# A change to a kernel

A Trainium2 kernel in raw Bass. Each change is traced through the code before it is run; then its result is given, and at the end why.

## The kernel

This version passes the check below. Parts that the changes do not touch are left out, as marked.

~~~python
from contextlib import ExitStack
import concourse.bass as bass
from concourse import mybir
def gat_stack_kernel(nc, x, edges, W1, a_src1, a_dst1, b1, W2, a_src2, a_dst2, b2,
                     W3, a_src3, a_dst3, b3, out):
    fp32, bf16 = mybir.dt.float32, mybir.dt.bfloat16
    i32, u8 = mybir.dt.int32, mybir.dt.uint8
    ALU, ACT, AX = mybir.AluOpType, mybir.ActivationFunctionType, mybir.AxisListType
    MAX_OVER_PARTITIONS = bass.bass_isa.ReduceOp.max
    N, D = x.shape
    E = edges.shape[0]
    H1 = W1.shape[1]
    KH = H1 // 128
    P = 125
    T = N // P
    WQ = 5
    NW = N // WQ
    WC = T * WQ
    WG = NW // P
    TW = P // WQ
    SLOTS = 256
    REAL = SLOTS - WQ
    KC = SLOTS // 128
    EP = E // P
    SAMPLE = 25
    NS = EP // SAMPLE
    CAP = 254
    CT = 5
    NC = T // CT
    CD = CT * P
    CW = CD // WQ
    RING = 5
    HW = D + 1
    AW = D + 2
    EX = EP + T
    U = 10
    EPS, SLOPE = 1e-5, 0.2
    SPAN_LIMIT = 110.0
    MAGIC = 12582912.0
    assert T * P == N and NW * WQ == N and WG * P == NW and EP * P == E and NS * SAMPLE == EP
    assert EX % U == 0 and WC == P
    x_v = x.rearrange("(t p) f -> p t f", p=P)
    out_v = out.rearrange("(t p) f -> p t f", p=P)
    rest_d = nc.dram_tensor("count_rest", (P, T, N), fp32).ap()
    ctx = ExitStack()
    with ctx:
        def sb(name, shape, dt=fp32):
            return ctx.enter_context(nc.sbuf_tensor(name, shape, dt))
        def sem(name):
            return ctx.enter_context(nc.semaphore(name))
        C = sb("C", [P, NW * WC], u8)
        C4 = C[:, :].rearrange("p (w t q) -> p w t q", t=T, q=WQ)
        xr = sb("xr", [P, T, D])
        hA = sb("hA", [P, T, HW])
        hB = sb("hB", [128, T * HW])
        hB3 = hB[0:P, :].rearrange("p (t f) -> p t f", f=HW)
        iota_t = hB[:, 0:P * TW * KC // 2].bitcast(bf16).rearrange("p (c n) -> p c n", c=P)
        scratch = sb("scratch", [128, 2 * P * TW * KC])
        edge_sb = sb("edge_sb", [P, EP, 2], i32)
        gathered = sb("gathered", [P, WG, SLOTS * 2], i32)
        gath4 = gathered[:, :, :].rearrange("p g (e c) -> p g e c", c=2)
        key_lo = sb("key_lo", [128, NW, KC], bf16)
        key_col = sb("key_col", [128, NW, KC], bf16)
        ident = sb("ident", [128, 128])
        w1 = sb("w1", [D, H1])
        w1T = sb("w1T", [128, KH, D])
        w1v = sb("w1v", [D, 2])
# ... lines 68 to 94 left out
        neghalf = sb("neghalf", [P, T])
        ab = [sb(f"ab{L}", [P, T, 2]) for L in range(3)]
# ... lines 97 to 119 left out
        featT0 = sb("featT0", [D, CT * P])
        sc_b = scratch[:, :].bitcast(bf16)
        win_dst = hA[:, :, :].rearrange("p t f -> p (t f)")[:, 0:NW]
        before = sc_b[0:P, 0:NS * NW].rearrange("p (k w) -> p k w", k=NS)
        NSL = WG * SLOTS
        def slot_plane(i):
            return scratch[0:P, i * NSL:(i + 1) * NSL].rearrange("p (g e) -> p g e", g=WG)
        k_hi, k_lo, k_dl, k_ok, k_in = (slot_plane(i) for i in range(5))
        OH = P * TW * KC
# ... lines 129 to 131 left out
        g_at = 6 * EX
        g_iota = scratch[0:P, g_at:g_at + WQ * WC]
        g_plane = scratch[0:P, g_at + 640:g_at + 640 + WQ * WC]
        g_hot = scratch[0:P, g_at + 1280:g_at + 1280 + U * 3 * P].bitcast(bf16).rearrange(
            "p (u k c) -> p u k c", u=U, k=6)
        ringA = [scratch[0:P, i * CD:(i + 1) * CD] for i in range(RING)]
        ringB = [scratch[0:P, (RING + i) * CD:(RING + i + 1) * CD] for i in range(RING)]
        at = 2 * RING * CD
        top_a = scratch[0:P, at:at + CD]
        rest_sb = scratch[0:P, at + CD:at + 2 * CD]
# ... lines 142 to 149 left out
        at += CD
        h1T = scratch[:, at:at + KH * CD].rearrange("p (k n) -> p k n", k=KH)
        assert at + KH * CD <= 2 * OH and g_at + 1280 + U * 3 * P <= 2 * OH and NS * NW <= 4 * OH
        ps = ctx.enter_context(nc.psum_tensor("ps", [128, 8 * 512], fp32))
        def tiles(at, n=CT, width=P, rows=P):
            return ps[0:rows, at:at + 128 * n].rearrange("p (t c) -> p t c", c=128)[:, :, 0:width]
        def acc_at(t):
            return 512 * (t // 3) + HW * (t % 3)
        ROWU, ROWV, WORK = 1024, 1024 + 128 * CT, 2560
        def new_at(t):
            return WORK + 512 * (t // 3) + AW * (t % 3)
        acc3 = [ps[0:P, 0:3 * HW].rearrange("p (t f) -> p t f", f=HW),
                ps[0:P, 512:512 + 2 * HW].rearrange("p (t f) -> p t f", f=HW)]
        new3 = [ps[0:P, WORK:WORK + 3 * AW].rearrange("p (t f) -> p t f", f=AW),
                ps[0:P, WORK + 512:WORK + 512 + 2 * AW].rearrange("p (t f) -> p t f", f=AW)]
        PREP, VEC, AB0, CNT, COV = 2560, 2048, 3200, 3584, 3648
        HALF = [(0, (TW + 1) // 2, 0), ((TW + 1) // 2, TW, 2048)]
        edges_in = sem("edges_in")
        x_in = sem("x_in")
        weights_in = sem("weights_in")
        consts = sem("consts")
        dve_consts = sem("dve_consts")
        samples_ok = sem("samples_ok")
        before_ok = sem("before_ok")
        before_sum = sem("before_sum")
        start_lin = sem("start_lin")
        starts_ok = sem("starts_ok")
        gather_in = sem("gather_in")
        keys_lin = sem("keys_lin")
        keys_ok = sem("keys_ok")
        covered_sum = sem("covered_sum")
        flag_ok = sem("flag_ok")
        keys_T = sem("keys_T")
        keys_sb = sem("keys_sb")
        prep_T = sem("prep_T")
        prep_sb = sem("prep_sb")
        prep_v = sem("prep_v")
        prep_done = sem("prep_done")
        hots_ok = sem("hots_ok")
        half_ok = [sem("half0_ok"), sem("half1_ok")]
        half_out = [sem("half0_out"), sem("half1_out")]
        ones_col = sem("ones_col")
        gen_lin = sem("gen_lin")
# ... lines 193 to 203 left out
        ln_ready = sem("ln_ready")
        g0_ready = sem("g0_ready")
        g0_T = sem("g0_T")
        g0_sb = sem("g0_sb")
        ab0_ps = sem("ab0_ps")
        ab_ready = sem("ab_ready")
        ext_lin = sem("ext_lin")
        prep_lin = sem("prep_lin")
# ... lines 212 to 226 left out
        p_ready = sem("p_ready")
        pe_done = sem("pe_done")
        top_done = sem("top_done")
        top_T = sem("top_T")
# ... lines 231 to 236 left out
        feat_sb = sem("feat_sb")
        h1_ps = sem("h1_ps")
        h1_sb = sem("h1_sb")
        new_ps = sem("new_ps")
        new_sb = sem("new_sb")
        res_lin = sem("res_lin")
        x2_ready = sem("x2_ready")
        g_ready = sem("g_ready")
        y_ready = sem("y_ready")
        out_done = sem("out_done")
        rest_in = sem("rest_in")
        rest_e = sem("rest_e")
        rest_mx = sem("rest_mx")
        rest_p = sem("rest_p")
        rest_pe = sem("rest_pe")
        N_WEIGHTS, N_CONSTS = 15, 7
        TOPS_IN = [17, 12, 16]
        TOP_PE = [18, 13, 17]
        M_AT = [(19, 20, 20, 21), (15, 16, 17, 18), (18, 19, 20, 21)]
        ROWS_PE = [22, 20, 22]
        Z_AT = (4, 5, 6)
        STATS = (11, 12)
        POST_PE = [(8, 11, 14), (16, None, 20), (None, None, None)]
        POST_ACT = [(13, 16, 19), (18, 21, 24), (None, None, None)]
        LAYERS = 3
        h_of = [hA[:, :, :], hB3, hA[:, :, :]]
        new_of = [hB3, hA[:, :, :], None]
        def step_no(L, c, s):
            return (L * NC + c) * T + s
        block = ctx.enter_context(nc.Block())
        @block.sync
        def _(sp):
# ... lines 269 to 273 left out
            for k in range(KH):
                sp.dma_start(b1c[:, k:k + 1], b1[128 * k:128 * (k + 1)].unsqueeze(1)).then_inc(weights_in, 16)
            for i, a in enumerate((a_src1, a_dst1)):
                for k in range(KH):
                    sp.dma_start(av1[:, k, i:i + 1], a[128 * k:128 * (k + 1)].unsqueeze(1)).then_inc(weights_in, 16)
            for v, pair in ((av2, (a_src2, a_dst2)), (av3, (a_src3, a_dst3))):
                for i, a in enumerate(pair):
                    sp.dma_start(v[:, i:i + 1], a.unsqueeze(1)).then_inc(weights_in, 16)
            sp.dma_start(b2r[:, :], b2.unsqueeze(0).broadcast_to([P, D])).then_inc(weights_in, 16)
            sp.dma_start(b3r[:, :], b3.unsqueeze(0).broadcast_to([P, D])).then_inc(weights_in, 16)
            sp.wait_ge(flag_ok, 1)
            with sp.If(sp.value_load(general[0:1, 0:1], min_val=0, max_val=1)):
                with sp.Fori(0, P) as b:
                    first = sp.snap(b * WQ * WQ)
                    sp.wait_ge(gen_plane, b + 1)
                    sp.dma_start(rest_d[:, :, bass.ds(first, WQ * WQ)],
                                 g_plane.rearrange("p (t d) -> p t d", t=T)).then_inc(gen_stored, 16)
            def rest_loads(L, c):
                with sp.If(sp.value_load(general[0:1, 0:1], min_val=0, max_val=1)):
                    sp.wait_ge(gen_stored, 16 * P)
                    with sp.Fori(0, T) as s:
                        tile, first = sp.snap(s + 0), sp.snap(c * CD)
                        sp.wait_ge(rest_pe, step_no(L, c, s))
                        sp.wait_ge(counts_done, 1)
                        sp.dma_start(rest_sb, rest_d[:, bass.ds(tile, 1), bass.ds(first, CD)].rearrange(
                            "p t d -> p (t d)")).then_inc(rest_in, 16)
            def store(c):
                sp.wait_ge(y_ready, c + 1)
                sp.dma_start(out_v[:, bass.ds(c * CT, CT), :], xr[:, bass.ds(c * CT, CT), :]).then_inc(out_done, 16)
            for L in range(LAYERS - 1):
                with sp.Fori(0, NC) as c:
                    rest_loads(L, c)
            for c in range(NC):
# ... lines 307 to 309 left out
            store(NC - 1)
            sp.wait_ge(out_done, 16 * NC)
        @block.gpsimd
        def _(pool):
            g = nc.gpsimd
            g.iota(win_dst, [[WQ, NW]], 0, channel_multiplier=0,
                   allow_small_or_imprecise_dtypes=True).then_inc(consts, 1)
            g.iota(win_base[:, :], [[WQ * P, WG]], 0, channel_multiplier=WQ,
                   allow_small_or_imprecise_dtypes=True).then_inc(consts, 1)
            g.iota(gath4[:, :, REAL:SLOTS, :], [[WQ * P, WG], [1, WQ], [0, 2]], 0,
                   channel_multiplier=WQ).then_inc(consts, 1)
            g.memset(ident[:, :], 1.0).then_inc(consts, 1)
            pool.wait_ge(consts, 4)
            g.affine_select(out=ident[:, :], in_=ident[:, :], compare_op=ALU.is_equal, fill=0.0, base=0,
                            pattern=[[-1, 128]], channel_multiplier=1).then_inc(consts, 1)
            g.iota(iota_t, [[1, P], [0, TW * KC]], 0, channel_multiplier=0,
                   allow_small_or_imprecise_dtypes=True).then_inc(consts, 1)
            g.memset(neghalf[:, :], -0.5).then_inc(consts, 1)
            pool.wait_ge(consts, N_CONSTS)
            pool.wait_ge(starts_ok, 1)
            for i in range(WG):
                g.indirect_dma_start(gathered[:, i, 0:2 * REAL], None, edges,
                                     bass.IndirectOffsetOnAxis(ap=start_i[:, i:i + 1], axis=0)
                                     ).then_inc(gather_in, 16)
            def norm_scalars(var, mean, r, nb, half, n):
                g.tensor_scalar(r, var, EPS, None, ALU.add).then_inc(ln_pool, 1)
                pool.wait_ge(ln_pool, n + 1)
                g.tensor_tensor(r, r, half, ALU.pow).then_inc(ln_pool, 1)
                g.tensor_scalar(nb, mean, -1.0, None, ALU.mult).then_inc(ln_pool, 1)
                pool.wait_ge(ln_pool, n + 3)
                g.tensor_tensor(nb, nb, r, ALU.mult).then_inc(ln_ready, 1)
            pool.wait_ge(ln_stats, 1)
            norm_scalars(mv[:, :, 1], mv[:, :, 0], rstd[:, :], nbias[:, :], neghalf[:, :], 0)
            pool.wait_ge(hots_ok, T)
            g.memset(hB3[:, :, D:HW], 1.0).then_inc(ones_col, 1)
            def extremes(L):
                pool.wait_ge(ext_ready, L + 1)
                g.partition_all_reduce(extg[:, :], ext[:, :], P, MAX_OVER_PARTITIONS).then_inc(extg_ready, 1)
            def scaled_sums(c):
                pool.wait_ge(rz_ready, c + 1)
                pool.wait_ge(feat_T, c)
                g.tensor_tensor(agg, raw[:, :, 0:D], rz[:, :].unsqueeze(2).broadcast_to([P, CT, D]),
                                ALU.mult).then_inc(raw_used, 1)
# ... lines 353 to 365 left out
            def post(L, c):
                if L == 0:
                    scaled_sums(c)
                elif L == 1:
                    residual(L, c, b2r, x2_ready)
                    pool.wait_ge(ln_stats, c + 2)
                    pool.wait_ge(g_ready, c)
                    norm_scalars(mvc[:, :, 1], mvc[:, :, 0], rstd[:, 0:CT], nbias[:, 0:CT],
                                 neghalf[:, 0:CT], c * 3 + 3)
                else:
                    residual(L, c, b3r, y_ready)
            pool.wait_ge(weights_in, 16 * N_WEIGHTS)
            for L in range(LAYERS):
                extremes(L)
# ... lines 380 to 382 left out
        def _(dve):
# ... lines 384 to 390 left out
            dve.wait_ge(samples_ok, 1)
            dve.wait_ge(consts, N_CONSTS)
            for k in range(NS):
                v.tensor_scalar(before[:, k, :], win_dst, sampled[:, k:k + 1], None,
                                ALU.is_gt).then_inc(before_ok, 1)
            dve.wait_ge(before_sum, 1)
            v.tensor_scalar(start_f[:, :], ps[0:P, CNT:CNT + WG], float(SAMPLE), float(1 - SAMPLE),
                            ALU.mult, ALU.add).then_inc(start_lin, 1)
            dve.wait_ge(start_lin, 1)
# ... lines 400 to 408 left out
            last.then_inc(ln_stats, 1)
            v.memset(hA[:, :, D:HW], 1.0).then_inc(dve_consts, 1)
            dve.wait_ge(gather_in, 16 * WG)
            src, dst = gath4[:, :, :, 0], gath4[:, :, :, 1]
# ... lines 413 to 416 left out
            v.tensor_scalar(k_hi, k_hi, MAGIC, MAGIC, ALU.add, ALU.subtract).then_inc(keys_lin, 1)
            dve.wait_ge(keys_lin, 2)
            v.tensor_scalar(k_in, k_dl, 0.0, None, ALU.is_ge).then_inc(keys_lin, 1)
            dve.wait_ge(keys_lin, 3)
            v.scalar_tensor_tensor(k_lo, k_hi, -float(P), src, ALU.mult, ALU.add).then_inc(keys_lin, 1)
            dve.wait_ge(keys_lin, 4)
            v.scalar_tensor_tensor(k_ok, k_dl, float(WQ - 1), k_in, ALU.is_le, ALU.mult).then_inc(keys_lin, 1)
            v.scalar_tensor_tensor(k_hi, k_hi, float(WQ), k_dl, ALU.mult, ALU.add).then_inc(keys_lin, 1)
            dve.wait_ge(keys_lin, 7)
            v.scalar_tensor_tensor(k_hi, k_hi, 1.0, k_ok, ALU.add, ALU.mult).then_inc(keys_ok, 1)
            v.tensor_reduce(covered[:, :], k_ok, AX.XY, ALU.add).then_inc(keys_ok, 1)
            dve.wait_ge(covered_sum, 1)
            v.tensor_scalar(covers[:, :], ps[0:P, COV:COV + 1], float(E + N), None, ALU.is_equal)
            v.tensor_scalar(general[0:1, 0:1], ps[0:1, COV:COV + 1], float(E + N), None,
                            ALU.not_equal).then_inc(flag_ok, 1)
            dve.wait_ge(keys_sb, 1)
            def one_hots(t, i, behind):
                if behind:
                    dve.wait_ge(half_ok[1], t - 1)
                for hot, key in ((hot_lo[i], key_lo), (hot_col[i], key_col)):
                    keys = key[:, bass.ds(t * TW, TW), :].rearrange("p w k -> p (w k)")
                    last = v.tensor_tensor(hot, keys.unsqueeze(1).broadcast_to([128, P, TW * KC]), iota_t,
                                           ALU.is_equal)
                last.then_inc(hots_ok, 1)
            one_hots(0, 0, False)
            one_hots(1, 1, False)
            with dve.Fori(2, T - 1, 2) as t:
                one_hots(t, 0, True)
                one_hots(t + 1, 1, True)
            one_hots(T - 1, 0, True)
            dve.wait_ge(half_out[0], T)
            dve.wait_ge(half_out[1], T)
            dve.wait_ge(flag_ok, 1)
            with dve.If(dve.value_load(general[0:1, 0:1], min_val=0, max_val=1)):
                n = [0]
                def then(ins):
                    n[0] += 1
                    ins.then_inc(gen_lin, 1)
                    dve.wait_ge(gen_lin, n[0])
# ... lines 456 to 468 left out
                then(v.scalar_tensor_tensor(g_col, g_hi, float(WQ), g_dst, ALU.mult, ALU.add))
                then(v.scalar_tensor_tensor(g_col, g_win, float(WC - WQ), g_col, ALU.mult, ALU.add))
                for w in range(WQ):
                    then(v.tensor_copy(g_iota[:, WC * w:WC * (w + 1)], win_dst[:, 0:WC]))
# ... lines 473 to 476 left out
                HAND = EX // U
                with dve.Fori(0, P) as b:
# ... lines 479 to 495 left out
                    last.then_inc(gen_plane, 1)
                    v.tensor_scalar(g_shift, g_shift, -float(WQ * WC), None, ALU.add).then_inc(gen_out, 1)
                    dve.wait_ge(gen_out, b + 1)
                dve.wait_ge(gen_stored, 16 * P)
            v.memset(rz[:, :], 0.0).then_inc(counts_done, 1)
            def scalars(L):
                a, b = ab[L][:, :, 0], ab[L][:, :, 1]
                dve.wait_ge(ab_ready, L + 1)
                v.tensor_scalar(a_neg[:, :], a, -1.0, None, ALU.mult).then_inc(ext_lin, 1)
                v.tensor_reduce(ext[:, 0:1], a, AX.X, ALU.max)
# ... lines 506 to 539 left out
            def top_step(L, c, s):
                counts = C4[:, bass.ds(c * CW, CW), s, :]
                top = top_a.rearrange("p (w q) -> p w q", q=WQ)
                if s == 0:
                    if not (L == 0 and isinstance(c, int) and c == 0):
                        dve.wait_ge(top_T, L * NC + c)
                    v.tensor_scalar(top, counts, a_unit[:, 0:1], None, ALU.min).then_inc(top_done, 1)
                else:
                    dve.wait_ge(top_done, step_no(L, c, s))
                    v.scalar_tensor_tensor(top, counts, a_unit[:, s:s + 1], top, ALU.min,
                                           ALU.max).then_inc(top_done, 1)
            def top_rows(L, c, first, part):
                n = L * NC + c
                tc = bass.ds(c * CT, CT)
                if part == 0:
                    dve.wait_ge(top_T, n + 1)
                    v.tensor_reduce(mu[:, :], tiles(WORK), AX.X, ALU.max).then_inc(top_max, 1)
                elif part == 1:
                    dve.wait_ge(top_max, n + 1)
# ... lines 559 to 564 left out
                else:
# ... lines 566 to 568 left out
                    dve.wait_ge(m_lin, 3 * n + 2)
                    v.tensor_tensor(e_top[:, :], ab[L][:, tc, 1], m_top[:, :], ALU.subtract).then_inc(m_lin, 1)
                    v.scalar_tensor_tensor(uv[:, 1, :], ab[L][:, tc, 1], SLOPE, m_top[:, :], ALU.mult,
                                           ALU.subtract)
# ... lines 573 to 598 left out
            def statistics(c):
                dve.wait_ge(x2_ready, c + 1)
                dve.wait_ge(ln_ready, c + 1)
                for t in range(CT):
                    last = v.bn_stats(bn6c[:, t, :], xr[:, bass.ds(c * CT + t, 1), :].rearrange("p o f -> p (o f)"))
                last.then_inc(ln_lin, 1)
            def aggregate():
                for t in range(CT):
                    last = v.bn_aggr(mvc[:, t, :], bn6c[:, t, :])
                last.then_inc(ln_stats, 1)
            def rest_steps(L, c):
                with dve.If(dve.value_load(general[0:1, 0:1], min_val=0, max_val=1)):
                    with dve.Fori(0, T) as s:
                        dve.wait_ge(rest_e, step_no(L, c, s) + 1)
                        v.tensor_tensor(ringB[RING - 1], ringA[RING - 1], ringB[RING - 1], ALU.max).then_inc(rest_mx, 1)
                        dve.wait_ge(rest_mx, step_no(L, c, s) + 1)
                        dve.wait_ge(rest_in, 16 * (step_no(L, c, s) + 1))
                        v.scalar_tensor_tensor(ringA[RING - 1], ringB[RING - 1], 2.0, rest_sb, ALU.min,
                                               ALU.mult).then_inc(rest_p, 1)
            def chunk(L, c, first, last_chunk, two_exps):
                k = 0
                for s in range(T):
                    n = step_no(L, c, s)
                    A, B = ringA[s % RING], ringB[s % RING]
# ... lines 623 to 650 left out
                    if s == RING - 1 and two_exps:
                        rest_steps(L, c)
            def layer(L, two_exps):
                chunk(L, 0, True, False, two_exps)
                with dve.Fori(1, NC - 1) as c:
                    chunk(L, c, False, False, two_exps)
                chunk(L, NC - 1, False, True, two_exps)
            for L in range(LAYERS):
                scalars(L)
# ... lines 660 to 663 left out
                for part in range(4):
                    top_rows(L, 0, True, part)
                dve.wait_ge(mode_ready, L + 1)
                dve.wait_ge(floor_ready, L + 1)
                with dve.If(dve.value_load(careful[0:1, 0:1], min_val=0, max_val=1)):
                    layer(L, True)
                with dve.Else():
                    layer(L, False)
                for part in range(3):
# ... lines 673 to 678 left out
        def _(act):
            a_ = nc.scalar
            act.wait_ge(prep_T, 1)
            a_.activation(w1T[:, :, :], ps[:, PREP:PREP + KH * 128].rearrange("p (k f) -> p k f", k=KH), ACT.Copy)
            a_.activation(w2T[:, :, :], ps[:, PREP + 256:PREP + 512].rearrange("p (k f) -> p k f", k=KH), ACT.Copy)
            a_.activation(w3T[:, :], ps[:, PREP + 512:PREP + 640], ACT.Copy).then_inc(prep_sb, 1)
            act.wait_ge(prep_v, 1)
            a_.activation(w1v[:, :], ps[:, VEC:VEC + 2], ACT.Copy)
            for k in range(KH):
                a_.activation(w2[:, k, D:AW], ps[:, VEC + 2 + 2 * k:VEC + 4 + 2 * k], ACT.Copy)
            a_.activation(w3[:, D:AW], ps[:, VEC + 6:VEC + 8], ACT.Copy).then_inc(prep_done, 1)
            act.wait_ge(before_sum, 1)
            act.wait_ge(ln_ready, 1)
            for t in range(T):
                last = a_.activation(hA[:, t, 0:D], xr[:, t, :], ACT.Relu, bias=nbias[:, t:t + 1],
                                     scale=rstd[:, t:t + 1])
            last.then_inc(g0_ready, 1)
            for c in range(NC):
                act.wait_ge(g0_T, c + 1)
                if c:
                    act.wait_ge(ab0_ps, c)
                a_.activation(featT0[:, :].rearrange("p (t n) -> p t n", n=P), tiles(0, rows=D),
                              ACT.Copy).then_inc(g0_sb, 1)
            act.wait_ge(ab0_ps, NC)
            a_.activation(ab[0][:, :, :], ps[0:P, AB0:AB0 + 2 * T].rearrange("p (t i) -> p t i", i=2),
                          ACT.Copy).then_inc(ab_ready, 1)
            act.wait_ge(keys_T, 1)
            for k in range(KC):
                a_.activation(key_lo[:, :, k].rearrange("p (g w) -> p g w", g=WG),
                              tiles(128 * WG * k, WG, rows=128), ACT.Copy)
            for k in range(KC):
                last = a_.activation(key_col[:, :, k].rearrange("p (g w) -> p g w", g=WG),
                                     tiles(128 * WG * (KC + k), WG, rows=128), ACT.Copy, bias=-1.0)
            last.then_inc(keys_sb, 1)
            with act.Fori(0, T) as t:
                for i, (w0, w1_, at_) in enumerate(HALF):
                    act.wait_ge(half_ok[i], t + 1)
                    a_.activation(C[:, bass.ds((t * TW + w0) * WC, (w1_ - w0) * WC)].rearrange(
                        "p (w c) -> p w c", c=WC), tiles(at_, w1_ - w0), ACT.Copy).then_inc(half_out[i], 1)
            def exps(A, B, a, al, out_sem):
                a_.activation(A.rearrange("p (t n) -> p t n", n=P), tiles(ROWU), ACT.Exp, bias=a)
                a_.activation(B.rearrange("p (t n) -> p t n", n=P), tiles(ROWV), ACT.Exp,
                              bias=al).then_inc(out_sem, 1)
            def rest_steps(L, c):
                act.wait_ge(flag_ok, 1)
                with act.If(act.value_load(general[0:1, 0:1], min_val=0, max_val=1)):
                    act.wait_ge(pe_done, step_no(L, c, RING))
                    with act.Fori(0, T) as s:
                        act.wait_ge(rest_pe, step_no(L, c, s))
                        one = bass.ds(s, 1)
                        exps(ringA[RING - 1], ringB[RING - 1], ab[L][:, one, 0], a_leak[:, one], rest_e)
            def move_sums(L, c):
                n = L * NC + c
                act.wait_ge(pe_done, step_no(L, c, T))
                act.wait_ge(raw_used, n)
                for i, (t0, t1) in enumerate(((0, 3), (3, CT))):
                    last = a_.activation(raw[:, t0:t1, :], acc3[i], ACT.Copy)
                last.then_inc(raw_ready, 1)
            def copy_featT(L, c):
                act.wait_ge(feat_T, L * NC + c + 1)
                a_.activation(featT.rearrange("p (t n) -> p t n", n=P), tiles(WORK, rows=D),
                              ACT.Copy).then_inc(feat_sb, 1)
            def hidden(c):
                act.wait_ge(h1_ps, c + 1)
                for k in range(KH):
                    last = a_.activation(h1T[:, k, :].rearrange("p (t n) -> p t n", n=P),
                                         tiles(WORK + 128 * CT * k, rows=128), ACT.Relu, bias=b1c[:, k:k + 1])
                last.then_inc(h1_sb, 1)
            def new_features(L, c):
                act.wait_ge(new_ps, L * NC + c + 1)
                if L == 0:
                    act.wait_ge(ones_col, 1)
                for i, (t0, t1) in enumerate(((0, 3), (3, CT))):
                    tc = bass.ds(c * CT + t0, t1 - t0)
                    a_.activation(new_of[L][:, tc, 0:D], new3[i][:, :, 0:D], ACT.Copy)
                    last = a_.activation(ab[L + 1][:, tc, :], new3[i][:, :, D:AW], ACT.Copy)
                last.then_inc(new_sb, 1)
            def normalise(c):
                act.wait_ge(ln_ready, c + 2)
                act.wait_ge(feat_T, NC + c)
                for t in range(CT):
                    one = bass.ds(c * CT + t, 1)
                    last = a_.activation(gn[:, t, :], xr[:, one, :].rearrange("p o f -> p (o f)"), ACT.Relu,
                                         bias=nbias[:, t:t + 1], scale=rstd[:, t:t + 1])
                last.then_inc(g_ready, 1)
            def chunk(L, c, first, two_exps):
                tc = bass.ds(c * CT, CT)
                for s in range(T):
                    if s == 0:
                        act.wait_ge(rows_ready, L * NC + c + 1)
                    if not (L == 0 and first and s < RING):
                        act.wait_ge(pe_done, step_no(L, c, s) - (RING - 1))
                    A = ringA[s % RING]
                    if two_exps:
                        exps(A, ringB[s % RING], ab[L][:, s, 0:1], a_leak[:, s:s + 1], e_ready)
                    else:
                        a_.activation(A.rearrange("p (t n) -> p t n", n=P), tiles(ROWU), ACT.Exp,
                                      bias=ab[L][:, s, 0:1]).then_inc(e_ready, 1)
                    if s == 0:
                        act.wait_ge(back_ready, L * NC + c + 1)
                        a_.activation(kappa[:, tc], back[:, :], ACT.Exp).then_inc(kappa_ready, 1)
                    if not first:
                        if s == RING - 2:
                            move_sums(L, c - 1)
                        if s == POST_ACT[L][0]:
                            if L == 1:
                                normalise(c - 1)
# ... lines 786 to 792 left out
                        if s == POST_ACT[L][2]:
                            new_features(L, c - 1)
                    if s == RING - 1 and two_exps:
                        rest_steps(L, c)
            def layer(L, two_exps):
                chunk(L, 0, True, two_exps)
                with act.Fori(1, NC) as c:
                    chunk(L, c, False, two_exps)
            for L in range(LAYERS):
                act.wait_ge(shift_ready, L + 1)
                a_.activation(floor[:, :], ab[L][:, :, 0], ACT.Exp, bias=shift[:, :],
                              scale=SLOPE).then_inc(floor_ready, 1)
                act.wait_ge(counts_done, 1)
                act.wait_ge(mode_ready, L + 1)
                with act.If(act.value_load(careful[0:1, 0:1], min_val=0, max_val=1)):
                    layer(L, True)
                with act.Else():
                    layer(L, False)
                move_sums(L, NC - 1)
# ... lines 812 to 817 left out
                if L < 2:
                    new_features(L, NC - 1)
                    act.wait_ge(new_sb, (L + 1) * NC)
                    act.sem_inc(ab_ready, 1)
        @block.tensor
        def _(pe):
            mm, tr = nc.tensor.matmul, nc.tensor.transpose
            pe.wait_ge(dve_consts, 1)
            for k in range(NS):
                pe.wait_ge(before_ok, k + 1)
                for g in range(WG):
                    last = mm(ps[0:P, CNT + g:CNT + g + 1], before[:, k, P * g:P * (g + 1)], ones_b[:, :],
                              start=(k == 0 and g == 0), stop=(k == NS - 1), skip_group_check=True)
            last.then_inc(before_sum, 1)
            pe.wait_ge(weights_in, 16 * N_WEIGHTS)
            pe.wait_ge(consts, N_CONSTS)
            for k in range(KH):
                tr(ps[:, PREP + 128 * k:PREP + 128 * (k + 1)], w1[:, 128 * k:128 * (k + 1)], ident[:, :])
            for k in range(KH):
                tr(ps[:, PREP + 256 + 128 * k:PREP + 384 + 128 * k], w2[:, k, 0:D], ident[:, :])
            tr(ps[:, PREP + 512:PREP + 640], w3[:, 0:D], ident[:, :]).then_inc(prep_T, 1)
            pe.wait_ge(prep_sb, 1)
            for k in range(KH):
                mm(ps[:, VEC:VEC + 2], w1T[:, k, :], av1[:, k, :], start=(k == 0), stop=(k == KH - 1))
            for k in range(KH):
                mm(ps[:, VEC + 2 + 2 * k:VEC + 4 + 2 * k], w2T[:, k, :], av2[:, :], start=True, stop=True)
            mm(ps[:, VEC + 6:VEC + 8], w3T[:, :], av3[:, :], start=True, stop=True).then_inc(prep_v, 1)
            pe.wait_ge(g0_ready, 1)
            pe.wait_ge(prep_done, 1)
            for c in range(NC):
                if c:
                    pe.wait_ge(g0_sb, c)
                for t in range(CT):
                    last = tr(ps[0:D, 128 * t:128 * t + P], hA[:, c * CT + t, 0:D], ident[0:P, 0:P])
                last.then_inc(g0_T, 1)
                pe.wait_ge(g0_sb, c + 1)
                for t in range(CT):
                    n = AB0 + 2 * (c * CT + t)
                    last = mm(ps[0:P, n:n + 2], featT0[:, P * t:P * (t + 1)], w1v[:, :], start=True, stop=True)
                last.then_inc(ab0_ps, 1)
            pe.wait_ge(keys_ok, 2)
            for i, key in enumerate((k_lo, k_hi)):
                for k in range(KC):
                    for g in range(WG):
                        n = 128 * (WG * (KC * i + k) + g)
                        last = tr(ps[0:128, n:n + P], key[:, g, 128 * k:128 * (k + 1)], ident[0:P, 0:P])
            last.then_inc(keys_T, 1)
            mm(ps[0:P, COV:COV + 1], ones_f[:, :], covered[:, :], start=True, stop=True).then_inc(covered_sum, 1)
            def count(t, i):
                pe.wait_ge(hots_ok, t + 1)
                for j, (w0, w1_, at_) in enumerate(HALF):
                    pe.wait_ge(half_out[j], t)
                    for w in range(w0, w1_):
                        o = at_ + 128 * (w - w0)
                        for k in range(KC):
                            last = mm(ps[0:P, o:o + WC], hot_lo[i][:, :, KC * w + k], hot_col[i][:, :, KC * w + k],
                                      start=(k == 0), stop=(k == KC - 1))
                    last.then_inc(half_ok[j], 1)
            pe.wait_ge(keys_sb, 1)
            with pe.Fori(0, T - 1, 2) as t:
                count(t, 0)
                count(t + 1, 1)
            count(T - 1, 0)
            pe.wait_ge(flag_ok, 1)
            with pe.If(pe.value_load(general[0:1, 0:1], min_val=0, max_val=1)):
                HAND = EX // U
                pe.wait_ge(half_out[0], T)
                pe.wait_ge(half_out[1], T)
                with pe.Fori(0, P) as b:
                    pe.wait_ge(gen_out, b)
                    mm(ps[0:P, 0:512], zeros[:, 0:P], zeros[:, 0:512], start=True, stop=False)
                    mm(ps[0:P, 512:512 + P], zeros[:, 0:P], zeros[:, 0:P], start=True, stop=False)
                    with pe.Fori(0, HAND) as i:
                        pe.wait_ge(gen_hots, b * HAND + i + 1)
                        for u in range(U):
                            for w in range(WQ):
                                last = mm(ps[0:P, 128 * w:128 * w + WC], g_hot[:, u, 0, :], g_hot[:, u, 1 + w, :],
                                          start=False, stop=False, skip_group_check=True)
                        last.then_inc(gen_mm, 1)
                    mm(ps[0:P, 0:512], zeros[:, 0:P], zeros[:, 0:512], start=False, stop=True)
                    mm(ps[0:P, 512:512 + P], zeros[:, 0:P], zeros[:, 0:P], start=False,
                       stop=True).then_inc(gen_sum, 1)
            def top_transpose(L, c, first):
                n = L * NC + c
                pe.wait_ge(top_done, step_no(L, c, T))
                if not (L == 0 and first):
                    pe.wait_ge(top_max, n)
                for t in range(CT):
                    last = tr(ps[0:P, WORK + 128 * t:WORK + 128 * t + P], top_a[:, P * t:P * (t + 1)],
                              ident[0:P, 0:P])
                last.then_inc(top_T, 1)
            def rows(L, c, first, two_exps):
                n = L * NC + c
                pe.wait_ge(uv_ready, n + 1)
                if not (L == 0 and first):
                    pe.wait_ge(e_ready, step_no(L, c, 0))
                for i, at_ in enumerate((ROWU, ROWV) if two_exps else (ROWU,)):
                    for t in range(CT):
                        last = tr(ps[0:P, at_ + 128 * t:at_ + 128 * t + P],
                                  uv[:, i, t:t + 1].broadcast_to([P, P]), ident[0:P, 0:P])
                last.then_inc(rows_ready, 1)
            def products(L, A, feat, out_sem, last_of_group):
                for t in range(CT):
                    last = mm(ps[0:P, acc_at(t):acc_at(t) + HW], A[:, P * t:P * (t + 1)], feat,
                              start=False, stop=last_of_group, skip_group_check=last_of_group and t not in (2, CT - 1))
                last.then_inc(out_sem, 1)
            def rest_steps(L, c):
                with pe.If(pe.value_load(general[0:1, 0:1], min_val=0, max_val=1)):
                    with pe.Fori(0, T) as s:
                        pe.wait_ge(rest_p, step_no(L, c, s) + 1)
                        products(L, ringA[RING - 1], h_of[L][:, bass.ds(s, 1), :].rearrange("p o f -> p (o f)"),
                                 rest_pe, False)
            def feat_transposes(L, c, source, ready, n, tops=None):
                pe.wait_ge(ready, n)
                pe.wait_ge(top_max, L * NC + (c if tops is None else tops) + 1)
                for t in range(CT):
                    last = tr(ps[0:D, WORK + 128 * t:WORK + 128 * t + P], source[:, t, :], ident[0:P, 0:P])
                last.then_inc(feat_T, 1)
            def hidden(c):
                pe.wait_ge(feat_sb, c + 1)
                for k in range(KH):
                    for t in range(CT):
                        o = WORK + 128 * (CT * k + t)
                        last = mm(ps[:, o:o + P], w1[:, 128 * k:128 * (k + 1)], featT[:, P * t:P * (t + 1)],
                                  start=True, stop=True)
                last.then_inc(h1_ps, 1)
            def new_features(L, c):
# ... lines 945 to 956 left out
                last.then_inc(new_ps, 1)
            def chunk(L, c, first, last_chunk, two_exps):
                if not (L == 0 and first):
                    pe.wait_ge(raw_ready, L * NC + c)
                for at_, n in ((0, 3 * HW), (512, 2 * HW)):
                    mm(ps[0:P, at_:at_ + n], zeros[:, 0:P], zeros[:, 0:n], start=True, stop=False)
                for s in range(T):
                    pe.wait_ge(p_ready, step_no(L, c, s) + 1)
                    products(L, ringA[s % RING], h_of[L][:, s, :], pe_done, s == T - 1)
                    if s == RING - 1 and two_exps:
# ... lines 967 to 982 left out
                    if s == ROWS_PE[L] and not last_chunk:
                        rows(L, c + 1, False, two_exps)
            def layer(L, two_exps):
                rows(L, 0, True, two_exps)
                chunk(L, 0, True, False, two_exps)
                with pe.Fori(1, NC - 1) as c:
                    chunk(L, c, False, False, two_exps)
                chunk(L, NC - 1, False, True, two_exps)
# ... lines 991 to 1006 left out
def kernel(**inputs):
# ... lines 1008 to 1023 left out
    aps = {n: nc.dram_tensor("in_" + n, a.shape, mb.dt.from_np(a.dtype), kind="ExternalInput").ap()
           for n, a in arrays.items()}
    out = nc.dram_tensor("out", inputs["x"].shape, mb.dt.float32, kind="ExternalOutput").ap()
# ... lines 1027 to 1030 left out
~~~

## The check

Each version is built for the chip and then run in the instruction-level simulator with its race detector on. The run must end, and the outputs must be finite and agree with the reference within bounds. A version can fail by a data race, a semaphore race, a deadlock, NaN or inf, wrong values, a read of memory that it has not written, or a refusal by the build. The simulator fills memory that was never written with NaN and refuses most reads of bytes that still belong to an earlier tile.

## Change 1, to the kernel above

~~~diff
--- before.py
+++ after.py
@@ -22,7 +22,7 @@
     REAL = SLOTS - WQ
     KC = SLOTS // 128
     EP = E // P
-    SAMPLE = 25
+    SAMPLE = 33
     NS = EP // SAMPLE
     CAP = 254
     CT = 5
@@ -162,12 +162,14 @@
                 ps[0:P, 512:512 + 2 * HW].rearrange("p (t f) -> p t f", f=HW)]
         new3 = [ps[0:P, WORK:WORK + 3 * AW].rearrange("p (t f) -> p t f", f=AW),
                 ps[0:P, WORK + 512:WORK + 512 + 2 * AW].rearrange("p (t f) -> p t f", f=AW)]
-        PREP, VEC, AB0, CNT, COV = 2560, 2048, 3200, 3584, 3648
+        PREP, VEC, AB0, CNT, COV = 2560, 2048, 1792, 3584, 3648
+        G0T = [3584 + 128 * t for t in range(4)] + [1664]
         HALF = [(0, (TW + 1) // 2, 0), ((TW + 1) // 2, TW, 2048)]
         edges_in = sem("edges_in")
         x_in = sem("x_in")
         weights_in = sem("weights_in")
         consts = sem("consts")
+        iota_ready = sem("iota_ready")
         dve_consts = sem("dve_consts")
         samples_ok = sem("samples_ok")
         before_ok = sem("before_ok")
@@ -249,7 +251,7 @@
         rest_mx = sem("rest_mx")
         rest_p = sem("rest_p")
         rest_pe = sem("rest_pe")
-        N_WEIGHTS, N_CONSTS = 15, 7
+        N_WEIGHTS, N_CONSTS = 15, 6
         TOPS_IN = [17, 12, 16]
         TOP_PE = [18, 13, 17]
         M_AT = [(19, 20, 20, 21), (15, 16, 17, 18), (18, 19, 20, 21)]
@@ -322,9 +324,9 @@
             pool.wait_ge(consts, 4)
             g.affine_select(out=ident[:, :], in_=ident[:, :], compare_op=ALU.is_equal, fill=0.0, base=0,
                             pattern=[[-1, 128]], channel_multiplier=1).then_inc(consts, 1)
+            g.memset(neghalf[:, :], -0.5).then_inc(consts, 1)
             g.iota(iota_t, [[1, P], [0, TW * KC]], 0, channel_multiplier=0,
-                   allow_small_or_imprecise_dtypes=True).then_inc(consts, 1)
-            g.memset(neghalf[:, :], -0.5).then_inc(consts, 1)
+                   allow_small_or_imprecise_dtypes=True).then_inc(iota_ready, 1)
             pool.wait_ge(consts, N_CONSTS)
             pool.wait_ge(starts_ok, 1)
             for i in range(WG):
@@ -429,6 +431,7 @@
             v.tensor_scalar(covers[:, :], ps[0:P, COV:COV + 1], float(E + N), None, ALU.is_equal)
             v.tensor_scalar(general[0:1, 0:1], ps[0:1, COV:COV + 1], float(E + N), None,
                             ALU.not_equal).then_inc(flag_ok, 1)
+            dve.wait_ge(iota_ready, 1)
             dve.wait_ge(keys_sb, 1)
             def one_hots(t, i, behind):
                 if behind:
@@ -693,15 +696,6 @@
                 last = a_.activation(hA[:, t, 0:D], xr[:, t, :], ACT.Relu, bias=nbias[:, t:t + 1],
                                      scale=rstd[:, t:t + 1])
             last.then_inc(g0_ready, 1)
-            for c in range(NC):
-                act.wait_ge(g0_T, c + 1)
-                if c:
-                    act.wait_ge(ab0_ps, c)
-                a_.activation(featT0[:, :].rearrange("p (t n) -> p t n", n=P), tiles(0, rows=D),
-                              ACT.Copy).then_inc(g0_sb, 1)
-            act.wait_ge(ab0_ps, NC)
-            a_.activation(ab[0][:, :, :], ps[0:P, AB0:AB0 + 2 * T].rearrange("p (t i) -> p t i", i=2),
-                          ACT.Copy).then_inc(ab_ready, 1)
             act.wait_ge(keys_T, 1)
             for k in range(KC):
                 a_.activation(key_lo[:, :, k].rearrange("p (g w) -> p g w", g=WG),
@@ -710,11 +704,20 @@
                 last = a_.activation(key_col[:, :, k].rearrange("p (g w) -> p g w", g=WG),
                                      tiles(128 * WG * (KC + k), WG, rows=128), ACT.Copy, bias=-1.0)
             last.then_inc(keys_sb, 1)
-            with act.Fori(0, T) as t:
-                for i, (w0, w1_, at_) in enumerate(HALF):
-                    act.wait_ge(half_ok[i], t + 1)
-                    a_.activation(C[:, bass.ds((t * TW + w0) * WC, (w1_ - w0) * WC)].rearrange(
-                        "p (w c) -> p w c", c=WC), tiles(at_, w1_ - w0), ACT.Copy).then_inc(half_out[i], 1)
+            for c in range(NC):
+                with act.Fori(c * CT, (c + 1) * CT) as t:
+                    for i, (w0, w1_, at_) in enumerate(HALF):
+                        act.wait_ge(half_ok[i], t + 1)
+                        a_.activation(C[:, bass.ds((t * TW + w0) * WC, (w1_ - w0) * WC)].rearrange(
+                            "p (w c) -> p w c", c=WC), tiles(at_, w1_ - w0), ACT.Copy).then_inc(half_out[i], 1)
+                act.wait_ge(g0_T, c + 1)
+                if c:
+                    act.wait_ge(ab0_ps, c)
+                a_.activation(featT0[:, 0:4 * P].rearrange("p (t n) -> p t n", n=P), tiles(G0T[0], 4, rows=D), ACT.Copy)
+                a_.activation(featT0[:, 4 * P:CT * P], ps[0:D, G0T[4]:G0T[4] + P], ACT.Copy).then_inc(g0_sb, 1)
+            act.wait_ge(ab0_ps, NC)
+            a_.activation(ab[0][:, :, :], ps[0:P, AB0:AB0 + 2 * T].rearrange("p (t i) -> p t i", i=2),
+                          ACT.Copy).then_inc(ab_ready, 1)
             def exps(A, B, a, al, out_sem):
                 a_.activation(A.rearrange("p (t n) -> p t n", n=P), tiles(ROWU), ACT.Exp, bias=a)
                 a_.activation(B.rearrange("p (t n) -> p t n", n=P), tiles(ROWV), ACT.Exp,
@@ -767,7 +770,8 @@
                     if s == 0:
                         act.wait_ge(rows_ready, L * NC + c + 1)
                     if not (L == 0 and first and s < RING):
-                        act.wait_ge(pe_done, step_no(L, c, s) - (RING - 1))
+                        behind = RING - 2 if two_exps and s == 2 * RING - 1 else RING - 1
+                        act.wait_ge(pe_done, step_no(L, c, s) - behind)
                     A = ringA[s % RING]
                     if two_exps:
                         exps(A, ringB[s % RING], ab[L][:, s, 0:1], a_leak[:, s:s + 1], e_ready)
@@ -842,19 +846,6 @@
             for k in range(KH):
                 mm(ps[:, VEC + 2 + 2 * k:VEC + 4 + 2 * k], w2T[:, k, :], av2[:, :], start=True, stop=True)
             mm(ps[:, VEC + 6:VEC + 8], w3T[:, :], av3[:, :], start=True, stop=True).then_inc(prep_v, 1)
-            pe.wait_ge(g0_ready, 1)
-            pe.wait_ge(prep_done, 1)
-            for c in range(NC):
-                if c:
-                    pe.wait_ge(g0_sb, c)
-                for t in range(CT):
-                    last = tr(ps[0:D, 128 * t:128 * t + P], hA[:, c * CT + t, 0:D], ident[0:P, 0:P])
-                last.then_inc(g0_T, 1)
-                pe.wait_ge(g0_sb, c + 1)
-                for t in range(CT):
-                    n = AB0 + 2 * (c * CT + t)
-                    last = mm(ps[0:P, n:n + 2], featT0[:, P * t:P * (t + 1)], w1v[:, :], start=True, stop=True)
-                last.then_inc(ab0_ps, 1)
             pe.wait_ge(keys_ok, 2)
             for i, key in enumerate((k_lo, k_hi)):
                 for k in range(KC):
@@ -873,11 +864,27 @@
                             last = mm(ps[0:P, o:o + WC], hot_lo[i][:, :, KC * w + k], hot_col[i][:, :, KC * w + k],
                                       start=(k == 0), stop=(k == KC - 1))
                     last.then_inc(half_ok[j], 1)
+            def attention_terms(c):
+                for t in range(CT):
+                    n = AB0 + 2 * (c * CT + t)
+                    last = mm(ps[0:P, n:n + 2], featT0[:, P * t:P * (t + 1)], w1v[:, :], start=True, stop=True)
+                last.then_inc(ab0_ps, 1)
             pe.wait_ge(keys_sb, 1)
-            with pe.Fori(0, T - 1, 2) as t:
-                count(t, 0)
-                count(t + 1, 1)
-            count(T - 1, 0)
+            pe.wait_ge(g0_ready, 1)
+            pe.wait_ge(prep_done, 1)
+            for c in range(NC):
+                with pe.Fori(c * CT, (c + 1) * CT - 1, 2) as t:
+                    count(t, c % 2)
+                    count(t + 1, 1 - c % 2)
+                count((c + 1) * CT - 1, c % 2)
+                if c:
+                    pe.wait_ge(g0_sb, c)
+                    attention_terms(c - 1)
+                for t in range(CT):
+                    last = tr(ps[0:D, G0T[t]:G0T[t] + P], hA[:, c * CT + t, 0:D], ident[0:P, 0:P])
+                last.then_inc(g0_T, 1)
+            pe.wait_ge(g0_sb, NC)
+            attention_terms(NC - 1)
             pe.wait_ge(flag_ok, 1)
             with pe.If(pe.value_load(general[0:1, 0:1], min_val=0, max_val=1)):
                 HAND = EX // U
~~~

### Trace

1. The diff, hunk by hunk.
 - `SAMPLE` 25 → 33: `NS`, `before`, `start_f` scale.
 - `AB0` 3200 → 1792; new `G0T = [3584, 3712, 3840, 3968, 1664]`; new semaphore `iota_ready`.
 - `N_CONSTS` 7 → 6; Pool: `neghalf` memset moved ahead of the `iota_t` iota, which now increments `iota_ready`; DVE waits on `iota_ready`.
 - ACT: the g0 block (`featT0`, `ab[0]`) leaves its place before `keys_T` and goes among the copies of `C`.
 - ACT `chunk`: `behind` is 3 instead of 4 at s = 9 with two exps.
 - PE: the block with waits `g0_ready`, `prep_done`, `g0_sb` leaves its place before `keys_ok`; transposes and `attention_terms` go between groups of `count`.

2. Sizes. `WC == P` gives T = 25, N = 3125, NW = 625, WG = 5, TW = 25, KC = 2, NC = 5. OH = 6250. With SAMPLE 25 the asserts need EP to be an odd multiple of 25, at most 1000. With 33, EP must also divide by 33, which EP = 825 meets (NS = 25, EX = 850). E is not printed, so this is consistent rather than proven. The start formula becomes 33·(count − 1) + 1, still just past the last sample with a smaller destination. A window then tolerates 251 − 33 or so real edges, against a mean of 165; the `covers`/`general` flag catches a miss. The clamp of the starts is left out.

3. Pool constants. Increments of `consts`: win_dst 1, win_base 2, gath4 tail 3, ident memset 4, affine_select 5, neghalf 6. `wait_ge(consts, 6)` therefore covers every one except `iota_t`. Does anything read `iota_t` early? Only `one_hots`, behind `dve.wait_ge(iota_ready, 1)`. The Pool write of `hB3[:, :, D:HW]` comes after `hots_ok` = T, hence after the iota too. This closes.

4. PSUM map, 512 columns to a bank. HALF 0: 13 tiles, 0–1660, banks 0–3, the thirteenth at 1536 in bank 3. HALF 1: 12 tiles from 2048, banks 4–6. G0T: four in bank 7, one at 1664–1788 in bank 3. AB0: 1792–1841, bank 3. CNT 3584 and COV 3648 in bank 7. No G0T or AB0 bytes overlap a count half. Each accumulation in bank 3 is two adjacent matmuls in PE order, so a later `start=True` clears no open group.

5. Does G0T[0] (3584–3708) overwrite COV at 3648 while DVE reads it? PE reaches the first transposes after `count(4, 0)`, which waited `hots_ok` ≥ 5. DVE increments that after `covers` and `general`; the Trainium skill's PSUM page says the VectorE queue is strict FIFO. DVE's read of CNT precedes `starts_ok`, the gathers and `keys_ok`. Both reads are finished before the write.

6. Handshake of counts and g0. c = 0: PE counts t = 0..4 with slots 0,1,0,1,0, then transposes, `g0_T` = 1. ACT copies t = 0..4, waits `g0_T` ≥ 1, copies, `g0_sb` = 1. c = 1: slots start at `c % 2` = 1 for t = 5, ending with t = 9 in slot 1; PE waits `g0_sb` ≥ 1, does `attention_terms(0)`, `ab0_ps` = 1, transposes, `g0_T` = 2. ACT waits `g0_T` ≥ 2 and `ab0_ps` ≥ 1. c = 4: t = 20..24, ending in slot 0, matching DVE's `one_hots(T - 1, 0, True)`. Finally `g0_sb` ≥ 5, `attention_terms(4)`, `ab0_ps` = 5, and ACT's wait for NC is met. No cycle exists here.

7. Bank 3 during these groups. After `count(4, 0)`, PE writes G0T[4] in bank 3. What orders ACT's copy of HALF 0 for t = 4, whose thirteenth tile is in bank 3? The last PE waits are `half_out[0]` ≥ 4 and `half_out[1]` ≥ 4, which cover the copies for t = 3 only. ACT's copy for t = 4 is allowed by `half_ok[0]` ≥ 5, given before PE even issues HALF 1. So ACT may read 1536–1660 while PE writes 1664–1788, and later AB0 at 1792 (c = 1: `g0_sb` ≥ 1 is older than ACT's copy for t = 9). The bytes differ, but bank and partitions match. The skill's PSUM page says a TensorE write and a ScalarE read in one bank and quadrant at once collide, whether or not the bytes are the same. ACT's copy of 1625 elements is about as long as the PE's 24 matmuls of HALF 1, so the overlap is plausible in time.

8. The removed PE block also carried `pe.wait_ge(prep_done, 1)`, now placed after `keys_sb`. Which accesses did it guard? ACT reads `ps[:, VEC:VEC + 2]`, then VEC+2..VEC+5 and VEC+6..VEC+7, i.e. 2048–2055, after `act.wait_ge(prep_v, 1)`; only its last read increments `prep_done`. PE's next work after `prep_v` is now `pe.wait_ge(keys_ok, 2)` and the key transposes at `n = 128 * (WG * (KC * i + k) + g)`. For i = 1, k = 1, g = 1 this is 128·16 = 2048, writing 2048–2172. Those are the very bytes of VEC.

9. Is that write ordered behind ACT's read by another path? `keys_ok` comes from DVE, after `gather_in`; the gathers come from Pool after `starts_ok`; that follows `before_sum`, given by PE before any weight preparation. None of the printed waits on that chain depends on ACT. A few DVE lines before it are left out, and nothing printed points to an ACT semaphore there. Before the change PE waited both `g0_ready` and `prep_done` ahead of these transposes; now neither stands there. If the weights arrive late, `keys_ok` may already be 2 when `prep_v` fires, and PE may overwrite VEC while ACT copies it into `w1v`, `w2`, `w3`. A write after read on the same bytes is left unordered.

10. Remaining places. PREP (banks 5, 6) is still protected by `prep_sb`. The `behind` change at s = 9 waits step − 3, i.e. for products through s = 6 − 1 = 5, whose exps were already issued: stricter, and no deadlock. ACT's `ab[0]` read of bank 3 precedes `ab_ready`, which gates the layer's rows into bank 3. General-path matmuls use banks 0–1 after `half_out` = T.

11. Weighing. The counters close and the data placement is sound by value. Two orderings are lost: VEC bytes against the key transposes, met first and on identical bytes, then bank 3 between the HALF 0 copy and G0T[4]/AB0. Neither depends on input values. The forecast is a report from the race detector on the PSUM accesses, before any comparison of outputs.

Verdict before the run: it fails with a data race (chance of passing: 9 in 100).

### Result

The version failed with a data race.

~~~text
PsumBankConflict: PSUM bank conflict (core 0): PE WRITE(ps) and the earlier Activation READ(ps) both use PSUM bank 4, partitions 0-31, and nothing orders them: the earlier instruction is Activation instruction #7 and engine PE is only synchronized with Activation instructions through #3.
Prior Instruction I-5663 : ACT Activation out=[dt.float32@w3_set+128:[[130, 128], [1, 2]]] in=[dt.float32@ps_set+2054:[[4096, 128], [1, 2]], 0, 1, 0] func=ActivationFunctionType.Copy  update:S[prep_done]++1
Current Instruction I-7813 :  PE Matmult out=[dt.float32@ps_set+2048:[[4096, 128], [1, 125]]] in=[dt.float32@ident_set:[[128, 125], [1, 125]], dt.float32@scratch_set+384:[[12500, 125], [1, 128]]] start_tensor_calc=True stop_tensor_calc=True is_transpose=True tile_size=(128, 128) tile_position=(0, 0) 
~~~

## Trying a fix

Steps 8 and 9 found it: I-5663 reads ps+2054 (VEC, bank 4); I-7813 writes 2048, past Activation #3 only. The `prep_done` wait must precede the key transposes. Step 7's bank 3 needs `half_out[0]` before G0T/AB0 and, conversely, `g0_sb` before the next counts.

~~~diff
--- before.py
+++ after.py
@@ -847,4 +847,5 @@
                 mm(ps[:, VEC + 2 + 2 * k:VEC + 4 + 2 * k], w2T[:, k, :], av2[:, :], start=True, stop=True)
             mm(ps[:, VEC + 6:VEC + 8], w3T[:, :], av3[:, :], start=True, stop=True).then_inc(prep_v, 1)
+            pe.wait_ge(prep_done, 1)
             pe.wait_ge(keys_ok, 2)
             for i, key in enumerate((k_lo, k_hi)):
@@ -872,12 +873,13 @@
             pe.wait_ge(keys_sb, 1)
             pe.wait_ge(g0_ready, 1)
-            pe.wait_ge(prep_done, 1)
             for c in range(NC):
+                if c:
+                    pe.wait_ge(g0_sb, c)
                 with pe.Fori(c * CT, (c + 1) * CT - 1, 2) as t:
                     count(t, c % 2)
                     count(t + 1, 1 - c % 2)
                 count((c + 1) * CT - 1, c % 2)
+                pe.wait_ge(half_out[0], (c + 1) * CT)
                 if c:
-                    pe.wait_ge(g0_sb, c)
                     attention_terms(c - 1)
                 for t in range(CT):
~~~

`prep_done` comes after the last VEC read, so bank 4 is ordered. In bank 3 each count copy now precedes G0T[4] and AB0, and each G0T[4] copy precedes the next counts. No cycle appears: ACT finishes a group's copies before waiting for `g0_T`, and `g0_sb` = c needs only `ab0_ps` = c - 1. The remaining risk is in left-out lines, such as the start clamp under SAMPLE 33, or in an unseen conflict; passing is likely. Chance of passing: 85 in 100.

The patched version passed the check.

The run confirms the patched program as a whole; no run tested the bank 3 waits alone, and it was not run on a chip. The patch cures the fault and keeps the change's parts. It gives up the overlap of ACT's copy into `featT0` with the next group's counts, HALF 1 included, which needs no such wait. The forecast's "needs only `ab0_ps` = c - 1" is false: `g0_sb` = c also needs `g0_T` = c.

## Why change 1 failed

The deciding rule is in the message and in the Trainium skill's page on PSUM: two engines that share a bank and quadrant need an ordering. Before the change `pe.wait_ge(prep_done, 1)` stood in front of the key transposes and gave it. By that page an overlap on a chip raises a collision and can corrupt the read. A transpose landing earlier would replace the vectors outright. No chip run shows it.

The trace in hindsight. Steps 8 and 9 decided it: the removed wait, the column arithmetic, and no printed path from ACT to `keys_ok`. The message settles the doubt about the left-out DVE lines.

Step 11 is false in its count of two lost orderings. After `g0_T`, PE in the failing version goes on to `count(5, 1)` with only `half_out[0]` ≥ 5 for its HALF 0. Its thirteenth tile at 1536 may then be written while ACT still reads `G0T[4]` at 1664, also in bank 3. The patched version closes this third pair by waiting for `g0_sb` ≥ c before group c's counts, for each c above 0.

Step 7's fault was never reached by the failing run. The patched version lacks it: `pe.wait_ge(half_out[0], (c + 1) * CT)` precedes both `attention_terms(c - 1)` and the transposes of group c. Step 2 rested on an E that is not printed; the patched version keeps `SAMPLE` = 33 and passes, so the value builds.

To carry over. When a block moves to a later place on an engine's queue, list the waits that leave with it. For each instruction that now runs ahead of them, check whether another wait still orders it against the other engines' accesses to the same PSUM bank and quadrant, and against those to the same SBUF bytes where either side writes.
